# A change to a kernel

A Trainium2 kernel in raw Bass. Each change is traced through the code before it is run; then its result is given, and at the end why.

## The inputs

From the reference program:

~~~python
kernel_name = 'mk_adaln_d2_jaxref_r8_c28d15'
~~~

The reference program's inputs, by name, type and shape:

~~~text
L0_attn_x: float32 [16, 256, 128]
L0_attn_Wg: float32 [1, 128]
L0_attn_bg: float32 [1]
L0_attn_Wout: float32 [128, 128]
L0_attn_bout: float32 [128]
L0_ffn_m1: float32 [128, 64]
L0_ffn_m2: float32 [64, 8, 64]
L0_ffn_mb: float32 [8, 64]
L0_ffn_w1: float32 [128, 8, 64]
L0_ffn_w2: float32 [64, 8, 128]
L0_ffn_b2: float32 [128]
L0_c: float32 [16, 128]
L0_wmod: float32 [128, 768]
L1_attn_wq: float32 [1024, 128]
L1_attn_wk: float32 [1024, 128]
L1_attn_wv: float32 [1024, 128]
L1_attn_wo: float32 [128, 1024]
L1_ffn_U1: float32 [128, 32]
L1_ffn_V1: float32 [32, 512]
L1_ffn_b1: float32 [512]
L1_ffn_U2: float32 [512, 32]
L1_ffn_V2: float32 [32, 128]
L1_ffn_b2: float32 [128]
L1_c: float32 [16, 128]
L1_wmod: float32 [128, 768]
~~~

## The kernel

This version passes the check below. Parts that the changes do not touch are left out, as marked.

~~~python
from contextlib import ExitStack
import numpy as np
import concourse.bass as bass
from concourse import mybir
ALU = mybir.AluOpType
ACT = mybir.ActivationFunctionType
AX_X = mybir.AxisListType.X
F32 = mybir.dt.float32
F32R = mybir.dt.float32r
BF16 = mybir.dt.bfloat16
P = 128
B, T, D = 16, 256, 128
NT = T // P
TILES = B * NT
F = 512
FC = F // P
GROUPS, PICK = 8, 64
H, DH = 16, 64
HALF = DH // 2
PAIRS = H // 2
EPS = 1e-5
ROOT_STEPS = 12
ROWS = F + 3 * D
ROWS_SPLIT = 8
SWAP = [(i + 16) % 32 for i in range(32)]
TURN_AT = 2
V_AT = PAIRS - 4
WIDE = 4
class Signal:
    def __init__(self, ctx, nc, name, per_batch):
        self.sem = ctx.enter_context(nc.semaphore(name))
        self.per = per_batch
    def nth(self, t, n):
        return t * self.per + (self.per + n)
    def before(self, t, n):
        return t * self.per + n
def program(nc, a, out):
    ctx = ExitStack()
    with ctx:
        def sb(name, shape, dt=F32):
            return ctx.enter_context(nc.sbuf_tensor(name, shape, dt))
        def sem(name):
            return ctx.enter_context(nc.semaphore(name))
        signals = []
        def sig(name, per):
            signals.append(Signal(ctx, nc, name, per))
            return signals[-1]
        bank = [ctx.enter_context(nc.psum_tensor(f"bank{i}", [P, 512], F32)) for i in range(8)]
        x = sb("x", [P, TILES, D])
# ... lines 50 to 111 left out
        gate_hi, gate_lo, gate_a, gate_b = (
            r[0:B, i, :].rearrange("b (l k d) -> b l k d", l=2, k=2) for r in (rope_a, rope_b) for i in range(2))
        nmax = sb("nmax", [P, 4, NT])
        rsum = sb("rsum", [P, 4, NT])
        inv = sb("inv", [P, 4, NT])
        qk = gates0[:, 0:2048].rearrange("p (b a t) -> p b a t", b=4, a=2)
        oT = gates0[:, 2048:2560].rearrange("p (b t) -> p b t", b=2)
        probs = hid_flat[:, 0:1536].rearrange("p (b k) -> p b k", b=4)
        probsT = hid_flat[:, 1536:3072].rearrange("p (b k) -> p b k", b=4)
        s_x = sem("x_loaded")
        s_mod = sem("modulation_weights_loaded")
        s_const = sem("constants_loaded")
        s_rows = sem("bias_rows_spread")
        s_w = [sem(f"attention_weights_loaded_{i}") for i in range(2)]
        s_out = sem("output_stored")
        pre_v = sem("prologue_vector")
        pre_s = sem("prologue_scalar")
        pre_t = sem("prologue_tensor")
        x_stats = sem("input_statistics")
        w_split = sem("attention_weight_split")
        w_in_split = sem("feed_forward_weight_split")
        st_v = sem("rstd_vector_step")
        st_s = sem("rstd_root")
        def phase(tag, **counts):
            return {k: sig(f"{tag}_{k}", v) for k, v in counts.items()}
        L1 = phase("scan", xn=WIDE, xT=WIDE, h=WIDE, z=WIDE, g=WIDE, keep=WIDE, gh=WIDE, scanned=WIDE,
                   y=WIDE, gated=WIDE, x=WIDE, stats=WIDE)
        L2 = phase("pick", xn=1, xT=1, h=1, hi=1, lo=1, logits=2, top=2, hits=2, hitsT_ps=1, hitsT=1,
                   first=1, picked=2, hidden=1, hid=2, y=1, gated=1, x=1, stats=1)
        L3 = phase("attn", xn=1, xT=1, h=1, hi=1, lo=1, v_ps=4, v=4, qk_ps=PAIRS, swapped=PAIRS, mul=PAIRS,
                   mul2=PAIRS, rope=PAIRS, s=H, nmax=H, exp=H, inv=PAIRS, scaled=H, pT_ps=H, pT=H,
                   oT_ps=PAIRS, oT=PAIRS, y_add=PAIRS, gated=1, x=1, stats=1)
        L3["y"] = L3["y_add"]
        L4 = phase("gelu", xn=WIDE, xT=WIDE, h=WIDE, up=WIDE, act=WIDE * FC, y=WIDE, gated=WIDE, x=WIDE)
        MODS = [(cT, a["cT"]), (wmod, a["wmod"])]
        CONSTS = [
            (ident, a["ident"]), (wg, a["wg"]), (woutT, a["woutT"]), (rows, a["rows"]),
            (m1T, a["m1T"]), (m2, a["m2"]), (u1T, a["u1T"]), (v1, a["v1"]), (u2T, a["u2T"]), (v2, a["v2"]),
            (first, a["first"]), (causal, a["causal"]),
            (w2, a["w2"]), (b1, a["b1"]), (rope_tab, a["rope"]), (woT, a["woT"]),
        ]
        def full(tensor):
            return tensor[tuple(slice(None) for _ in tensor.shape)]
        block = ctx.enter_context(nc.Block())
        @block.sync
        def _(sp):
            for s in signals:
                sp.sem_inc(s.sem, s.per)
            for dst, src in MODS:
                sp.dma_start(full(dst), src).then_inc(s_mod, 16)
            for i in range(2):
# ... lines 163 to 176 left out
        N_CONST = 16 * (len(CONSTS) + 2)
        def row_tiles(t):
            return x[:, bass.ds(t * NT, NT), :]
        def ahead(t, n):
            return not isinstance(t, int) or t + n < B
        def started(t, n):
            return not isinstance(t, int) or t >= n
        def neighbours(t, p):
            return t + p // PAIRS, p % PAIRS
        @block.vector
        def _(dve):
            dve.memset(ones3[:, :], 1.0).then_inc(pre_v, 1)
            dve.memset(inv[:, :, :], 1.0).then_inc(pre_v, 1)
            dve.wait_ge(pre_s, 1)
            dve.tensor_tensor(silu[:, :, :], cT[:, :, :], silu_e[:, :, :], ALU.mult).then_inc(pre_v, 1)
            dve.wait_ge(s_const, N_CONST)
            for i in range(3):
# ... lines 194 to 199 left out
            for l in range(2):
                for k in range(4):
                    dve.tensor_scalar(modT[:, l, k, :], bank[0][:, (l * 4 + k) * B:(l * 4 + k + 1) * B],
                                      float(k % 2), None, ALU.add).then_inc(pre_v, 1)
            raw = bank[1][0:B, :].rearrange("b (l k d) -> b l k d", l=2, k=2)
            dve.tensor_copy(gate_row[:, :, :, :], raw).then_inc(pre_v, 1)
            dve.wait_ge(pre_v, 17)
            dve.tensor_scalar(gate_hi, gate_row[:, :, :, :], 0.25, None, ALU.max).then_inc(pre_v, 1)
            dve.tensor_scalar(gate_lo, gate_row[:, :, :, :], -0.25, None, ALU.min).then_inc(pre_v, 1)
            dve.wait_ge(pre_v, 19)
            def flat(t):
                return t.rearrange("b l k d -> b (l k d)")
            dve.scalar_tensor_tensor(out=flat(gate_a), in0=flat(gate_row[:, :, :, :]), scalar=0.0,
                                     in1=flat(gate_hi), op0=ALU.is_ge, op1=ALU.mult).then_inc(pre_v, 1)
            dve.scalar_tensor_tensor(out=flat(gate_b), in0=flat(gate_row[:, :, :, :]), scalar=0.0,
                                     in1=flat(gate_lo), op0=ALU.is_lt, op1=ALU.mult).then_inc(pre_v, 1)
            dve.wait_ge(pre_v, 21)
            dve.tensor_tensor(flat(gate_row[:, :, :, :]), flat(gate_a), flat(gate_b), ALU.add).then_inc(pre_v, 1)
# ... lines 218 to 221 left out
            def finish_rstd(n):
                done = [ROOT_STEPS * n]
                def then(ins, wait=True):
                    ins.then_inc(st_v, 1)
                    done[0] += 1
                    if wait:
                        dve.wait_ge(st_v, done[0])
                then(dve.tensor_tensor(apart[:, :], stats[:, :, 1], stats[:, :, 4], ALU.subtract), False)
                then(dve.tensor_tensor(mean[:, :], stats[:, :, 1], stats[:, :, 4], ALU.add), False)
                then(dve.tensor_tensor(var[:, :], stats[:, :, 2], stats[:, :, 5], ALU.add))
                then(dve.scalar_tensor_tensor(out=apart[:, :], in0=apart[:, :], scalar=0.25, in1=apart[:, :],
                                              op0=ALU.mult, op1=ALU.mult), False)
                then(dve.tensor_scalar(var[:, :], var[:, :], 1.0 / D, EPS, ALU.mult, ALU.add))
                then(dve.tensor_scalar(mean[:, :], mean[:, :], 0.5, None, ALU.mult), False)
                then(dve.tensor_tensor(var[:, :], var[:, :], apart[:, :], ALU.add))
                dve.wait_ge(st_s, n + 1)
                then(dve.reciprocal(rstd[:, :], root[:, :]))
                then(dve.tensor_tensor(newton[:, :], var[:, :], rstd[:, :], ALU.mult))
                then(dve.tensor_tensor(newton[:, :], newton[:, :], rstd[:, :], ALU.mult))
                then(dve.tensor_scalar(newton[:, :], newton[:, :], -0.5, 1.5, ALU.mult, ALU.add))
                then(dve.tensor_tensor(rstd[:, :], rstd[:, :], newton[:, :], ALU.mult))
                assert done[0] == ROOT_STEPS * (n + 1)
            def normalise(S, t, w, row, nth):
                dve.wait_ge(S["xT"].sem, S["xT"].before(t, nth))
                for j in range(NT):
                    i = row * NT + j
                    last = dve.tensor_scalar(
                        xn[:, w, j, :], x[:, bass.ds(i, 1), :].rearrange("p o d -> p (o d)"),
                        mean[:, bass.ds(i, 1)], rstd[:, bass.ds(i, 1)], ALU.subtract, ALU.mult)
                last.then_inc(S["xn"].sem, 1)
            def modulate(S, t, w, row, nth, psum, l, k):
                dve.wait_ge(S["xT"].sem, S["xT"].nth(t, nth))
                dve.tensor_scalar(hT[:, w, :], psum[:, 0:T], modT[:, l, 2 * k + 1, bass.ds(row, 1)],
                                  modT[:, l, 2 * k, bass.ds(row, 1)], ALU.mult, ALU.add).then_inc(S["h"].sem, 1)
            def add_gated(S, t, w, row, nth, psum, l, k, with_stats=True, y=None):
                dve.wait_ge(S["y"].sem, S["y"].nth(t, y or nth))
                gate_bc = gate[:, l, k, bass.ds(row, 1), :].to_broadcast([P, NT, D])
                dve.tensor_tensor(step[:, w, :, :], psum.rearrange("p (j d) -> p j d", j=NT), gate_bc, ALU.mult)\
                   .then_inc(S["gated"].sem, 1)
                dve.wait_ge(S["gated"].sem, S["gated"].nth(t, nth))
                dve.tensor_tensor(row_tiles(row), row_tiles(row), step[:, w, :, :], ALU.add).then_inc(S["x"].sem, 1)
                if not with_stats:
                    return
                dve.wait_ge(S["x"].sem, S["x"].nth(t, nth))
                for j in range(NT):
                    i = row * NT + j
                    last = dve.bn_stats(stats[:, bass.ds(i, 1), :].rearrange("p o s -> p (o s)"),
                                        x[:, bass.ds(i, 1), :].rearrange("p o d -> p (o d)"))
                last.then_inc(S["stats"].sem, 1)
            def scan_ahead(t):
                for w in range(WIDE):
                    normalise(L1, t, w, t * WIDE + w, w + 1)
                for w in range(WIDE):
                    dve.wait_ge(L1["z"].sem, L1["z"].before(t, w + 1))
                    modulate(L1, t, w, t * WIDE + w, w + 1, bank[2 * w + 1], 0, 0)
            def scan_group(t, more):
                for w in range(WIDE):
                    dve.wait_ge(L1["g"].sem, L1["g"].nth(t, w + 1))
                    dve.wait_ge(L1["scanned"].sem, L1["scanned"].before(t, w + 1))
                    dve.tensor_scalar(keep[:, w, :], g[:, w, :], -1.0, 1.0, ALU.mult, ALU.add)\
                       .then_inc(L1["keep"].sem, 1)
                    dve.tensor_tensor(gh[:, w, :], g[:, w, :], hT[:, w, :], ALU.mult).then_inc(L1["gh"].sem, 1)
                    dve.wait_ge(L1["keep"].sem, L1["keep"].nth(t, w + 1))
                    dve.wait_ge(L1["gh"].sem, L1["gh"].nth(t, w + 1))
                    dve.wait_ge(L1["y"].sem, L1["y"].before(t, w + 1))
                    dve.tensor_tensor_scan(scanned[:, w, :], keep[:, w, :], gh[:, w, :], 0.0,
                                           ALU.mult, ALU.add).then_inc(L1["scanned"].sem, 1)
                if more:
                    scan_ahead(t + 1)
                for w in range(WIDE):
                    add_gated(L1, t, w, t * WIDE + w, w + 1, bank[2 * w][:, 0:T], 0, 0)
            finish_rstd(0)
            dve.wait_ge(pre_v, 16)
# ... lines 295 to 299 left out
            def find_hits(t, j):
                groups = bank[1 + j][:, :].rearrange("p (g k) -> p g k", g=GROUPS)
                dve.wait_ge(L2["logits"].sem, L2["logits"].nth(t, j + 1))
                dve.wait_ge(L2["hitsT_ps"].sem, L2["hitsT_ps"].before(t, 1))
                dve.tensor_reduce(top[:, j, :], groups, AX_X, ALU.max).then_inc(L2["top"].sem, 1)
                dve.wait_ge(L2["top"].sem, L2["top"].nth(t, j + 1))
                dve.tensor_tensor(hits[:, j, :].rearrange("p (g k) -> p g k", g=GROUPS), groups,
                                  top[:, j, :].unsqueeze(2).to_broadcast([P, GROUPS, PICK]),
                                  ALU.is_ge).then_inc(L2["hits"].sem, 1)
            def pick_row(t, par):
                if ahead(t, 1):
                    for j in range(NT):
                        find_hits(t + 1, j)
                for c2 in range(2):
                    dve.wait_ge(L2["hidden"].sem, L2["hidden"].nth(t, 1))
                    dve.wait_ge(L2["picked"].sem, L2["picked"].nth(t, c2 + 1))
                    if started(t, 2):
                        dve.wait_ge(L2["y"].sem, L2["y"].before(t - 1, 1))
                    dve.scalar_tensor_tensor(
                        out=hid[:, par, 2 * c2:2 * c2 + 2, :].rearrange("p c t -> p (c t)"),
                        in0=bank[6 + c2][:, :], scalar=0.0,
                        in1=picked[:, 2 * c2:2 * c2 + 2, :].rearrange("p c t -> p (c t)"),
                        op0=ALU.max, op1=ALU.mult).then_inc(L2["hid"].sem, 1)
                if ahead(t, 3):
                    normalise(L2, t + 3, 1 - par, t + 3, 1)
                if started(t, 1):
                    add_gated(L2, t - 1, 1 - par, t - 1, 1, bank[0][:, 0:T], 0, 1)
            finish_rstd(1)
            for t in range(3):
                normalise(L2, t, t % 2, t, 1)
            for j in range(NT):
                find_hits(0, j)
            pick_row(0, 0)
            pick_row(1, 1)
            with dve.Fori(1, B // 2 - 2) as i:
                pick_row(2 * i, 0)
                pick_row(2 * i + 1, 1)
            for t in range(B - 4, B):
                pick_row(t, t % 2)
            add_gated(L2, B - 1, 1, B - 1, 1, bank[0][:, 0:T], 0, 1)
            dve.wait_ge(L2["stats"].sem, L2["stats"].nth(B - 1, 1))
            def rotate_swap(t, p):
                dve.wait_ge(L3["qk_ps"].sem, L3["qk_ps"].nth(t, p + 1))
                was = neighbours(t - 1, p + PAIRS - 2)
                dve.wait_ge(L3["rope"].sem, L3["rope"].nth(was[0], was[1] + 1))
                dve.stream_shuffle(rope_s[:, p % 2, :], bank[p % 2][:, :], SWAP).then_inc(L3["swapped"].sem, 1)
            def rotate_cos(t, p):
                dve.tensor_tensor(rope_a[:, p % 2, :], bank[p % 2][:, :],
                                  rope_tab[:, 0:2, :].rearrange("p a t -> p (a t)"), ALU.mult)\
                   .then_inc(L3["mul"].sem, 1)
            def row_max(t, h):
                s = bank[2 + h % 2]
                dve.wait_ge(L3["s"].sem, L3["s"].nth(t, h + 1))
                was = t - 1 + (h + H - 4) // H, (h + H - 4) % H
                dve.wait_ge(L3["exp"].sem, L3["exp"].nth(was[0], was[1] + 1))
                dve.tensor_reduce(nmax[:, h % 4, 0:1], s[:, 0:P], AX_X, ALU.max, negate=True)
                dve.tensor_reduce(nmax[:, h % 4, 1:2], s[:, P:3 * P], AX_X, ALU.max, negate=True)\
                   .then_inc(L3["nmax"].sem, 1)
            def divide(t, p):
                pair = slice(2 * p % 4, 2 * p % 4 + 2)
                dve.wait_ge(L3["exp"].sem, L3["exp"].nth(t, 2 * p + 2))
                dve.reciprocal(inv[:, pair, :], rsum[:, pair, :]).then_inc(L3["inv"].sem, 1)
                dve.wait_ge(L3["inv"].sem, L3["inv"].nth(t, p + 1))
                for h in (2 * p, 2 * p + 1):
                    b = h % 4
                    dve.tensor_scalar(probs[:, b, 0:P], probs[:, b, 0:P], inv[:, b, 0:1], None, ALU.mult)
                    dve.tensor_scalar(probs[:, b, P:3 * P], probs[:, b, P:3 * P], inv[:, b, 1:2], None, ALU.mult)\
                       .then_inc(L3["scaled"].sem, 1)
            def turn_tiles(t, behind):
                dve.wait_ge(L3["lo"].sem, L3["lo"].before(t, 1))
                dve.wait_ge(L3["xT"].sem, L3["xT"].nth(t, 1))
                if behind:
                    dve.wait_ge(L3["pT"].sem, L3["pT"].nth(t - 1, 2 * TURN_AT + 2))
                for j in range(NT):
                    last = dve.tensor_scalar(hT[:, 0, j * P:(j + 1) * P], bank[4 + j][:, 3 * P:4 * P],
                                             modT[:, 1, 1, bass.ds(t, 1)], modT[:, 1, 0, bass.ds(t, 1)],
                                             ALU.mult, ALU.add)
                last.then_inc(L3["h"].sem, 1)
            def attend_row(t, par, more, start=False):
                def later(n):
                    row, pair = neighbours(t, p + n)
                    return [(row, pair)] if (more if p + n >= PAIRS else not start) else []
                for p in range(PAIRS):
                    for row, pair in later(1):
                        row_max(row, 2 * pair)
                    for row, pair in later(2):
                        rotate_cos(row, pair)
                    if more and p == TURN_AT - 1:
                        normalise(L3, t + 1, 0, t + 1, 1)
                    for row, pair in later(1):
                        row_max(row, 2 * pair + 1)
                    for row, pair in later(3):
                        rotate_swap(row, pair)
                    for row, pair in later(1):
                        divide(row, pair)
                    if not start and p == 0 and started(t, 1):
                        add_gated(L3, t - 1, 0, t - 1, 1, bank[7][:, 0:T], 1, 0, y=PAIRS)
                    if more and p == TURN_AT:
                        turn_tiles(t + 1, not start)
            finish_rstd(2)
            attend_row(-1, 1, True, start=True)
            attend_row(0, 0, True)
            attend_row(1, 1, True)
            with dve.Fori(1, B // 2 - 1) as i:
                attend_row(2 * i, 0, True)
                attend_row(2 * i + 1, 1, True)
            attend_row(B - 2, 0, True)
            attend_row(B - 1, 1, False)
            add_gated(L3, B - 1, 0, B - 1, 1, bank[7][:, 0:T], 1, 0, y=PAIRS)
            dve.wait_ge(L3["stats"].sem, L3["stats"].nth(B - 1, 1))
            def gelu_ahead(t):
                for w in range(WIDE):
                    normalise(L4, t, w, t * WIDE + w, w + 1)
            def gelu_group(t, more):
                for w in range(WIDE):
                    dve.wait_ge(L4["up"].sem, L4["up"].before(t, w + 1))
                    modulate(L4, t, w, t * WIDE + w, w + 1, bank[4 + w], 1, 1)
                if more:
                    gelu_ahead(t + 1)
                for w in range(WIDE):
                    add_gated(L4, t, w, t * WIDE + w, w + 1, bank[4 + w][:, 0:T], 1, 1, with_stats=False)
            finish_rstd(3)
            gelu_ahead(0)
# ... lines 423 to 426 left out
        def _(act):
# ... lines 428 to 444 left out
            def roots(n):
                act.wait_ge(st_v, ROOT_STEPS * n + 7)
                act.activation(root[:, :], var[:, :], ACT.Sqrt).then_inc(st_s, 1)
# ... lines 448 to 454 left out
            def modulate_split(t, par):
                act.wait_ge(L2["xT"].sem, L2["xT"].nth(t, 1))
                act.wait_ge(L2["lo"].sem, L2["lo"].before(t, 1))
                act.wait_ge(L2["hidden"].sem, L2["hidden"].before(t - 1, 1))
                shift, scale = modT[:, 0, 2, bass.ds(t, 1)], modT[:, 0, 3, bass.ds(t, 1)]
                act.activation(hT[:, 0, :], bank[0][:, 0:T], ACT.Identity, bias=shift, scale=scale)\
                   .then_inc(L2["h"].sem, 1)
                act.activation(h_hi[:, par, :], bank[0][:, 0:T], ACT.Identity, bias=shift, scale=scale)\
                   .then_inc(L2["hi"].sem, 1)
            def pick_row(t, par):
                act.wait_ge(L2["hitsT_ps"].sem, L2["hitsT_ps"].nth(t, 1))
                act.wait_ge(L2["first"].sem, L2["first"].before(t, 1))
                act.activation(hitsT[:, :, :].rearrange("p c t -> p (c t)"), bank[3][:, :].bitcast(BF16), ACT.Copy)\
                   .then_inc(L2["hitsT"].sem, 1)
                if ahead(t, 2):
                    modulate_split(t + 2, par)
                act.wait_ge(L2["first"].sem, L2["first"].nth(t, 1))
                for c2 in range(2):
                    act.wait_ge(L2["hid"].sem, L2["hid"].before(t, c2 + 1))
                    act.activation(picked[:, 2 * c2:2 * c2 + 2, :].rearrange("p c t -> p (c t)"),
                                   bank[4 + c2][:, :], ACT.Relu).then_inc(L2["picked"].sem, 1)
# ... lines 476 to 486 left out
            def v_out(t, u, par):
                act.wait_ge(L3["v_ps"].sem, L3["v_ps"].nth(t, u + 1))
                act.activation(val[:, par, u // 2, (u % 2) * 512:(u % 2 + 1) * 512], bank[u % 2][:, :], ACT.Copy)\
                   .then_inc(L3["v"].sem, 1)
            def probs_out(t, h):
                act.wait_ge(L3["pT_ps"].sem, L3["pT_ps"].nth(t, h + 1))
                was = neighbours(t - 1, h // 2 + PAIRS - 2)
                act.wait_ge(L3["oT_ps"].sem, L3["oT_ps"].nth(was[0], was[1] + 1))
                act.activation(probsT[:, h % 4, :], bank[4 + h % 2][:, 0:3 * P], ACT.Copy)\
                   .then_inc(L3["pT"].sem, 1)
            def exps(t, h):
                s = bank[2 + h % 2]
                act.wait_ge(L3["nmax"].sem, L3["nmax"].nth(t, h + 1))
                was = t - 1 + (h + H - 4) // H, (h + H - 4) % H
                act.wait_ge(L3["pT_ps"].sem, L3["pT_ps"].nth(was[0], was[1] + 1))
                act.activation(probs[:, h % 4, 0:P], s[:, 0:P], ACT.Exp, bias=nmax[:, h % 4, 0:1],
                               accum_out=rsum[:, h % 4, 0:1])
                act.activation(probs[:, h % 4, P:3 * P], s[:, P:3 * P], ACT.Exp, bias=nmax[:, h % 4, 1:2],
                               accum_out=rsum[:, h % 4, 1:2]).then_inc(L3["exp"].sem, 1)
            def heads_out(t, p):
                act.wait_ge(L3["oT_ps"].sem, L3["oT_ps"].nth(t, p + 1))
                was = neighbours(t - 1, p + PAIRS - 2)
                act.wait_ge(L3["y_add"].sem, L3["y_add"].nth(was[0], was[1] + 1))
                act.activation(oT[:, p % 2, :], bank[6][:, 0:T], ACT.Copy).then_inc(L3["oT"].sem, 1)
            def round_h(t, par):
                act.wait_ge(L3["h"].sem, L3["h"].nth(t, 1))
                act.wait_ge(L3["qk_ps"].sem, L3["qk_ps"].before(t, 1))
                act.activation(h_hi[:, par, :], hT[:, 0, :], ACT.Copy).then_inc(L3["hi"].sem, 1)
            def attend_row(t, par, more, start=False):
                for p in range(PAIRS):
                    if not start:
                        if p >= 1:
                            heads_out(t, p - 1)
                        elif started(t, 1):
                            heads_out(t - 1, PAIRS - 1)
                    if more and p == TURN_AT + 1:
                        round_h(t + 1, 1 - par)
                    for side in range(2):
                        if not start:
                            probs_out(t, 2 * p + side)
                        if not start and p + 1 < PAIRS:
                            exps(t, 2 * p + 2 + side)
                        if more and p == PAIRS - 1:
                            exps(t + 1, side)
                    if more and p >= V_AT:
                        v_out(t + 1, p - V_AT, 1 - par)
            attend_row(-1, 1, True, start=True)
            attend_row(0, 0, True)
            attend_row(1, 1, True)
            with act.Fori(1, B // 2 - 1) as i:
                attend_row(2 * i, 0, True)
                attend_row(2 * i + 1, 1, True)
            attend_row(B - 2, 0, True)
            attend_row(B - 1, 1, False)
            heads_out(B - 1, PAIRS - 1)
            roots(3)
            with act.Fori(0, B // WIDE) as t:
                for w in range(WIDE):
                    act.wait_ge(L4["y"].sem, L4["y"].before(t, w + 1))
                    act.wait_ge(L4["up"].sem, L4["up"].nth(t, w + 1))
                    for c in range(FC):
                        act.activation(hid[:, w, c, :], bank[2 * (w % 2) + c // 2][:, (c % 2) * T:(c % 2 + 1) * T],
                                       ACT.Gelu_apprx_tanh, bias=b1[:, c:c + 1]).then_inc(L4["act"].sem, 1)
        @block.gpsimd
        def _(pool):
# ... lines 552 to 566 left out
            with pool.Fori(0, B // 2) as i:
                for par in range(2):
# ... lines 569 to 571 left out
                    pool.tensor_tensor(h_lo[:, par, :], hT[:, 0, :], h_hi[:, par, :].bitcast(F32), ALU.subtract)\
                        .then_inc(L2["lo"].sem, 1)
            def rope(t, p):
                pool.wait_ge(L3["swapped"].sem, L3["swapped"].nth(t, p + 1))
                pool.tensor_tensor(rope_b[:, p % 2, :], rope_s[:, p % 2, :],
                                   rope_tab[:, 2:4, :].rearrange("p a t -> p (a t)"), ALU.mult)\
                    .then_inc(L3["mul2"].sem, 1)
                pool.wait_ge(L3["mul2"].sem, L3["mul2"].nth(t, p + 1))
                pool.wait_ge(L3["mul"].sem, L3["mul"].nth(t, p + 1))
                was = neighbours(t - 1, p + PAIRS - 4)
                pool.wait_ge(L3["s"].sem, L3["s"].nth(was[0], 2 * was[1] + 2))
                pool.tensor_tensor(qk[:, p % 4, :, :].rearrange("p a t -> p (a t)"), rope_a[:, p % 2, :],
                                   rope_b[:, p % 2, :], ALU.add).then_inc(L3["rope"].sem, 1)
            def split_h(t, par):
                pool.wait_ge(L3["h"].sem, L3["h"].nth(t, 1))
                pool.wait_ge(L3["hi"].sem, L3["hi"].nth(t, 1))
                pool.tensor_tensor(h_lo[:, par, :], hT[:, 0, :], h_hi[:, par, :].bitcast(F32), ALU.subtract)\
                    .then_inc(L3["lo"].sem, 1)
            def attend_row(t, par, more, start=False):
                for p in range(PAIRS):
                    if more and p == TURN_AT + 1:
                        split_h(t + 1, 1 - par)
                    if not start and p + 3 < PAIRS:
                        rope(t, p + 3)
                    if more and p + 3 >= PAIRS:
                        rope(t + 1, p + 3 - PAIRS)
            attend_row(-1, 1, True, start=True)
            attend_row(0, 0, True)
# ... lines 600 to 606 left out
        def _(pe):
# ... lines 608 to 625 left out
            for n in range(B):
# ... lines 627 to 635 left out
                last.then_inc(pre_t, 1)
            def to_d_major(S, t, w, nth, psum):
                pe.wait_ge(S["xn"].sem, S["xn"].nth(t, nth))
                for j in range(NT):
                    last = pe.transpose(psum[:, j * P:(j + 1) * P], xn[:, w, j, :], ident[:, :])
                last.then_inc(S["xT"].sem, 1)
            def bias(psum, k):
                return pe.matmul(psum, ones3[:, :], rows3[:, F + k * D:F + (k + 1) * D], start=False, stop=True)
            def scan_ahead(t):
                for w in range(WIDE):
                    pe.wait_ge(L1["g"].sem, L1["g"].before(t, w + 1))
                    to_d_major(L1, t, w, w + 1, bank[2 * w + 1])
            def scan_group(t, more):
                for w in range(WIDE):
                    pe.wait_ge(L1["h"].sem, L1["h"].nth(t, w + 1))
                    pe.matmul(bank[2 * w + 1][:, 0:T], wg[:, 0:1].to_broadcast([P, P]), hT[:, w, :],
                              start=True, stop=True).then_inc(L1["z"].sem, 1)
                for w in range(WIDE):
# ... lines 654 to 659 left out
                    last.then_inc(L1["y"].sem, 1)
                if more:
                    scan_ahead(t + 1)
            pe.wait_ge(pre_s, 1 + 3 + B)
# ... lines 664 to 668 left out
            def find_logits(t, par):
                pe.wait_ge(L2["hi"].sem, L2["hi"].nth(t, 1))
                pe.wait_ge(L2["lo"].sem, L2["lo"].nth(t, 1))
                for j in range(NT):
                    tok = slice(j * P, (j + 1) * P)
                    ps = bank[1 + j][:, :]
                    pe.wait_ge(L2["hits"].sem, L2["hits"].before(t, j + 1))
                    pe.matmul(ps, h_hi[:, par, tok], w_in_hi[:, 0:F], start=True, stop=False)
                    pe.matmul(ps, h_hi[:, par, tok], w_in_lo[:, 0:F], start=False, stop=False)
                    pe.matmul(ps, h_lo[:, par, tok], w_in_hi[:, 0:F], start=False, stop=False)
                    pe.matmul(ps, ones3[:, :], rows3[:, 0:F], start=False, stop=True)\
                      .then_inc(L2["logits"].sem, 1)
            def find_hidden(t, par):
                pe.wait_ge(L2["hid"].sem, L2["hid"].before(t, 2))
                for c in range(FC):
                    f = slice(F + c * P, F + (c + 1) * P)
                    ps = bank[6 + c // 2][:, (c % 2) * T:(c % 2 + 1) * T]
                    pe.matmul(ps, w_in_hi[:, f], h_hi[:, par, :], start=True, stop=False)
                    pe.matmul(ps, w_in_hi[:, f], h_lo[:, par, :], start=False, stop=False)
                    last = pe.matmul(ps, w_in_lo[:, f], h_hi[:, par, :], start=False, stop=True)
                last.then_inc(L2["hidden"].sem, 1)
            def pick_row(t, par):
                hits_ps = bank[3][:, :].bitcast(BF16)
                pe.wait_ge(L2["hitsT"].sem, L2["hitsT"].before(t, 1))
                for j in range(NT):
                    pe.wait_ge(L2["hits"].sem, L2["hits"].nth(t, j + 1))
                    for c in range(FC):
                        last = pe.transpose(hits_ps[:, c * T + j * P:c * T + (j + 1) * P],
                                            hits[:, j, c * P:(c + 1) * P], ident_bf[:, :])
                last.then_inc(L2["hitsT_ps"].sem, 1)
                if started(t, 2):
                    pe.wait_ge(L2["gated"].sem, L2["gated"].before(t - 1, 1))
                if ahead(t, 2):
                    to_d_major(L2, t + 2, par, 1, bank[0])
                if ahead(t, 1):
                    find_logits(t + 1, 1 - par)
                pe.wait_ge(L2["hitsT"].sem, L2["hitsT"].nth(t, 1))
                pe.wait_ge(L2["picked"].sem, L2["picked"].before(t, 2))
                for c in range(FC):
                    last = pe.matmul(bank[4 + c // 2][:, (c % 2) * T:(c % 2 + 1) * T], first_bf[:, :],
                                     hitsT[:, c, :], start=True, stop=True)
                last.then_inc(L2["first"].sem, 1)
                if started(t, 1):
                    feed_out(t - 1, 1 - par, t + 2)
                if ahead(t, 1):
                    find_hidden(t + 1, 1 - par)
            def feed_out(t, par, turned):
                turned = turned if ahead(turned, 0) else B - 1
                pe.wait_ge(L2["hi"].sem, L2["hi"].nth(turned, 1))
                pe.wait_ge(L2["hid"].sem, L2["hid"].nth(t, 2))
                for j in range(NT):
                    ps = bank[0][:, j * P:(j + 1) * P]
                    for c in range(FC):
                        pe.matmul(ps, hid[:, par, c, j * P:(j + 1) * P], w2[:, c, :], start=(c == 0), stop=False)
                    last = bias(ps, 1)
                last.then_inc(L2["y"].sem, 1)
            to_d_major(L2, 0, 0, 1, bank[0])
            pe.wait_ge(L2["hi"].sem, L2["hi"].nth(0, 1))
            to_d_major(L2, 1, 1, 1, bank[0])
            pe.wait_ge(w_in_split, 5)
            pe.wait_ge(L2["hi"].sem, L2["hi"].nth(1, 1))
            find_logits(0, 0)
            find_hidden(0, 0)
            pick_row(0, 0)
            pick_row(1, 1)
            with pe.Fori(1, B // 2 - 2) as i:
                pick_row(2 * i, 0)
                pick_row(2 * i + 1, 1)
            for t in range(B - 4, B):
                pick_row(t, t % 2)
            pe.wait_ge(L2["gated"].sem, L2["gated"].nth(B - 2, 1))
            feed_out(B - 1, 1, B - 1)
            def project_v(t, u, par):
                tok = slice(u // 2 * P, (u // 2 + 1) * P)
                cols = slice((u % 2) * 512, (u % 2 + 1) * 512)
                if u == 0:
                    pe.wait_ge(L3["lo"].sem, L3["lo"].nth(t, 1))
                was = neighbours(t - 1, u + V_AT + 2)
                pe.wait_ge(L3["mul"].sem, L3["mul"].nth(was[0], was[1] + 1))
                ps = bank[u % 2][:, :]
                pe.matmul(ps, h_hi[:, par, tok], w_hi[:, 2, cols], start=True, stop=False)
                pe.matmul(ps, h_hi[:, par, tok], w_lo[:, 2, cols], start=False, stop=False)
                pe.matmul(ps, h_lo[:, par, tok], w_hi[:, 2, cols], start=False, stop=True)\
                  .then_inc(L3["v_ps"].sem, 1)
            def project(t, p, par):
                was = neighbours(t - 1, p + PAIRS - 2)
                pe.wait_ge(L3["mul"].sem, L3["mul"].nth(was[0], was[1] + 1))
                if p < 4:
                    pe.wait_ge(L3["v"].sem, L3["v"].nth(t, p + 1))
                cols = slice(p * P, (p + 1) * P)
                for i in range(2):
                    ps = bank[p % 2][:, i * T:(i + 1) * T]
                    pe.matmul(ps, w_hi[:, i, cols], h_hi[:, par, :], start=True, stop=False)
                    pe.matmul(ps, w_hi[:, i, cols], h_lo[:, par, :], start=False, stop=False)
                    last = pe.matmul(ps, w_lo[:, i, cols], h_hi[:, par, :], start=False, stop=True)
                last.then_inc(L3["qk_ps"].sem, 1)
            def scores(t, h):
                p, side = h // 2, slice((h % 2) * DH, (h % 2 + 1) * DH)
                pe.wait_ge(L3["rope"].sem, L3["rope"].nth(t, p + 1))
                was = t - 1 + (h + H - 2) // H, (h + H - 2) % H
                pe.wait_ge(L3["exp"].sem, L3["exp"].nth(was[0], was[1] + 1))
                s = bank[2 + h % 2]
                q, k = qk[side, p % 4, 0, :], qk[side, p % 4, 1, :]
                pe.matmul(s[:, 0:P], q[:, 0:P], k[:, 0:P], start=True, stop=False)
                pe.matmul(s[:, 0:P], ident_bf[:, :], causal_bf[:, :], start=False, stop=True)
                pe.matmul(s[:, P:3 * P], q[:, P:T], k[:, :], start=True, stop=False)
                pe.matmul(s[:, 2 * P:3 * P], ident_bf[:, :], causal_bf[:, :], start=False, stop=True)\
                  .then_inc(L3["s"].sem, 1)
            def transpose_probs(t, h):
                pe.wait_ge(L3["scaled"].sem, L3["scaled"].nth(t, h + 1))
                was = t - 1 + (h + H - 2) // H, (h + H - 2) % H
                pe.wait_ge(L3["pT"].sem, L3["pT"].nth(was[0], was[1] + 1))
                for blk in range(3):
                    cols = slice(blk * P, (blk + 1) * P)
                    last = pe.transpose(bank[4 + h % 2][:, cols], probs[:, h % 4, cols], ident[:, :])
                last.then_inc(L3["pT_ps"].sem, 1)
            def transpose_tiles(t):
                pe.wait_ge(L3["xn"].sem, L3["xn"].nth(t, 1))
                for j in range(NT):
                    last = pe.transpose(bank[4 + j][:, 3 * P:4 * P], xn[:, 0, j, :], ident[:, :])
                last.then_inc(L3["xT"].sem, 1)
            def weigh(t, p, par):
                if p == 0:
                    pe.wait_ge(L3["v"].sem, L3["v"].nth(t, 4))
                was = neighbours(t - 1, p + PAIRS - 1)
                pe.wait_ge(L3["oT"].sem, L3["oT"].nth(was[0], was[1] + 1))
                pe.wait_ge(L3["pT"].sem, L3["pT"].nth(t, 2 * p + 2))
                for kt in range(NT):
                    for h in (2 * p, 2 * p + 1):
                        side = slice((h % 2) * DH, (h % 2 + 1) * DH)
                        last = pe.matmul(bank[6][side, kt * P:T], val[:, par, kt, h * DH:(h + 1) * DH],
                                         probsT[:, h % 4, 2 * kt * P:(2 + kt) * P], start=(kt == 0), stop=(kt == 1),
                                         skip_group_check=True)
                last.then_inc(L3["oT_ps"].sem, 1)
            def project_out(t, p):
                pe.wait_ge(L3["oT"].sem, L3["oT"].nth(t, p + 1))
                if p == 0:
                    pe.wait_ge(L3["gated"].sem, L3["gated"].before(t, 1))
                for j in range(NT):
                    last = pe.matmul(bank[7][:, j * P:(j + 1) * P], oT[:, p % 2, j * P:(j + 1) * P], woT[:, p, :],
                                     start=(p == 0 and j == 0), stop=(p == PAIRS - 1), skip_group_check=True)
                last.then_inc(L3["y_add"].sem, 1)
            def attend_row(t, par, more, start=False):
                for p in range(PAIRS):
                    if more and p == TURN_AT + 1 and not start:
                        pe.wait_ge(L3["h"].sem, L3["h"].nth(t + 1, 1))
                    for side in range(2):
                        if not start and p + 1 < PAIRS:
                            scores(t, 2 * p + 2 + side)
                        if more and p == PAIRS - 1:
                            scores(t + 1, side)
                        if more and p == TURN_AT and side == 0:
                            transpose_tiles(t + 1)
                        if not start:
                            transpose_probs(t, 2 * p + side)
                    if not start and p + 3 < PAIRS:
                        project(t, p + 3, par)
                    if more and p + 3 >= PAIRS:
                        project(t + 1, p + 3 - PAIRS, 1 - par)
                    if more and p >= V_AT:
                        project_v(t + 1, p - V_AT, 1 - par)
                    if not start:
                        if p >= 1:
                            project_out(t, p - 1)
                        elif started(t, 1):
                            project_out(t - 1, PAIRS - 1)
                        weigh(t, p, par)
            pe.wait_ge(w_split, 6)
            attend_row(-1, 1, True, start=True)
            attend_row(0, 0, True)
            attend_row(1, 1, True)
            with pe.Fori(1, B // 2 - 1) as i:
                attend_row(2 * i, 0, True)
                attend_row(2 * i + 1, 1, True)
# ... lines 843 to 845 left out
            def gelu_ahead(t):
                for w in range(WIDE):
                    pe.wait_ge(L4["gated"].sem, L4["gated"].before(t, w + 1))
                    to_d_major(L4, t, w, w + 1, bank[4 + w])
            def up(t, w):
                pe.wait_ge(L4["h"].sem, L4["h"].nth(t, w + 1))
                if w >= 2:
                    pe.wait_ge(L4["act"].sem, L4["act"].nth(t, FC * (w - 1)))
                else:
                    pe.wait_ge(L4["act"].sem, L4["act"].before(t, FC * (w + 3)))
                for c in range(FC):
                    last = pe.matmul(bank[2 * (w % 2) + c // 2][:, (c % 2) * T:(c % 2 + 1) * T],
                                     uv1[:, c * P:(c + 1) * P], hT[:, w, :], start=True, stop=True)
                last.then_inc(L4["up"].sem, 1)
            def down(t, w):
                pe.wait_ge(L4["act"].sem, L4["act"].nth(t, FC * (w + 1)))
                for j in range(NT):
                    ps = bank[4 + w][:, j * P:(j + 1) * P]
                    for c in range(FC):
                        pe.matmul(ps, hid[:, w, c, j * P:(j + 1) * P], uv2[:, c, :], start=(c == 0), stop=False)
                    last = bias(ps, 2)
                last.then_inc(L4["y"].sem, 1)
# ... lines 868 to 875 left out
def constants():
    inv_freq = (1.0 / np.float32(10000.0) ** (np.arange(0, DH, 2, dtype=np.float32) / np.float32(DH))).astype(np.float32)
    angle = np.outer(np.arange(T, dtype=np.float32), inv_freq).astype(np.float32)
    cos, sin = np.cos(angle).T, np.sin(angle).T
    lo, hi = slice(0, HALF // 2), slice(HALF // 2, HALF)
    cos4 = np.concatenate([cos[lo], cos[lo], cos[hi], cos[hi]] * 2)
    sin4 = np.concatenate([-sin[lo], sin[lo], -sin[hi], sin[hi]] * 2)
    scale = np.float32(DH ** -0.5)
    rope = np.stack([cos4 * scale, cos4, sin4 * scale, sin4], axis=1).astype(np.float32)
    i = np.arange(P)
    causal = np.where(i[None, :] > i[:, None], np.float32(-1e30), np.float32(0))
    same = (i[:, None] // PICK == i[None, :] // PICK) & (i[:, None] < i[None, :])
    first = np.eye(P, dtype=np.float32) - 2 * same.astype(np.float32)
    return {"ident": np.eye(P, dtype=np.float32), "causal": causal.astype(np.float32), "first": first, "rope": rope}
def kernel(**inputs):
    import numpy as _np
# ... lines 892 to 895 left out
    def paired(w):
        return w.reshape(H, 2, 2, HALF // 2, D).transpose(0, 2, 1, 3, 4).reshape(H * DH, D)
    wq, wk, wv = i["L1_attn_wq"], i["L1_attn_wk"], i["L1_attn_wv"]
    arrays = {
# ... lines 900 to 904 left out
        "woutT": i["L0_attn_Wout"].T,
        "rows": _np.concatenate([i["L0_ffn_mb"].reshape(F), i["L0_attn_bout"], i["L0_ffn_b2"], i["L1_ffn_b2"]])[None],
        "m1T": i["L0_ffn_m1"].T,
        "m2": i["L0_ffn_m2"].reshape(DH, F),
# ... lines 909 to 921 left out
    args = {k[3:-5]: nc.dram_tensor(k, v.shape, _mybir.dt.from_np(v.dtype), kind="ExternalInput").ap()
            for k, v in arrays.items()}
    out = nc.dram_tensor("out_0_dram", (P, TILES, D), F32, kind="ExternalOutput").ap()
    program(nc, args, out)
    r = _run(nc, [arrays], core_ids=[0])
    got = r.results[0]["out_0_dram"]
    return _np.ascontiguousarray(_np.asarray(got).transpose(1, 0, 2).reshape(B, T, D))
~~~

## The check

Each version is built for the chip and then run in the instruction-level simulator with its race detector on. The run must end, and the outputs must be finite and agree with the reference within bounds. A version can fail by a data race, a semaphore race, a deadlock, NaN or inf, wrong values, a read of memory that it has not written, or a refusal by the build. The simulator fills memory that was never written with NaN and refuses most reads of bytes that still belong to an earlier tile.

## Change 1, to the kernel above

~~~diff
--- before.py
+++ after.py
@@ -253,21 +253,26 @@
                 dve.wait_ge(S["xT"].sem, S["xT"].nth(t, nth))
                 dve.tensor_scalar(hT[:, w, :], psum[:, 0:T], modT[:, l, 2 * k + 1, bass.ds(row, 1)],
                                   modT[:, l, 2 * k, bass.ds(row, 1)], ALU.mult, ALU.add).then_inc(S["h"].sem, 1)
-            def add_gated(S, t, w, row, nth, psum, l, k, with_stats=True, y=None):
+            def apply_gate(S, t, w, row, nth, psum, l, k, y=None):
                 dve.wait_ge(S["y"].sem, S["y"].nth(t, y or nth))
                 gate_bc = gate[:, l, k, bass.ds(row, 1), :].to_broadcast([P, NT, D])
                 dve.tensor_tensor(step[:, w, :, :], psum.rearrange("p (j d) -> p j d", j=NT), gate_bc, ALU.mult)\
                    .then_inc(S["gated"].sem, 1)
+            def add_step(S, t, w, row, nth):
                 dve.wait_ge(S["gated"].sem, S["gated"].nth(t, nth))
                 dve.tensor_tensor(row_tiles(row), row_tiles(row), step[:, w, :, :], ALU.add).then_inc(S["x"].sem, 1)
-                if not with_stats:
-                    return
+            def new_stats(S, t, row, nth):
                 dve.wait_ge(S["x"].sem, S["x"].nth(t, nth))
                 for j in range(NT):
                     i = row * NT + j
                     last = dve.bn_stats(stats[:, bass.ds(i, 1), :].rearrange("p o s -> p (o s)"),
                                         x[:, bass.ds(i, 1), :].rearrange("p o d -> p (o d)"))
                 last.then_inc(S["stats"].sem, 1)
+            def add_gated(S, t, w, row, nth, psum, l, k, with_stats=True, y=None):
+                apply_gate(S, t, w, row, nth, psum, l, k, y)
+                add_step(S, t, w, row, nth)
+                if with_stats:
+                    new_stats(S, t, row, nth)
             def scan_ahead(t):
                 for w in range(WIDE):
                     normalise(L1, t, w, t * WIDE + w, w + 1)
@@ -338,10 +343,11 @@
                 pick_row(t, t % 2)
             add_gated(L2, B - 1, 1, B - 1, 1, bank[0][:, 0:T], 0, 1)
             dve.wait_ge(L2["stats"].sem, L2["stats"].nth(B - 1, 1))
-            def rotate_swap(t, p):
+            def rotate_ready(t, p):
                 dve.wait_ge(L3["qk_ps"].sem, L3["qk_ps"].nth(t, p + 1))
                 was = neighbours(t - 1, p + PAIRS - 2)
                 dve.wait_ge(L3["rope"].sem, L3["rope"].nth(was[0], was[1] + 1))
+            def rotate_swap(t, p):
                 dve.stream_shuffle(rope_s[:, p % 2, :], bank[p % 2][:, :], SWAP).then_inc(L3["swapped"].sem, 1)
             def rotate_cos(t, p):
                 dve.tensor_tensor(rope_a[:, p % 2, :], bank[p % 2][:, :],
@@ -355,10 +361,14 @@
                 dve.tensor_reduce(nmax[:, h % 4, 0:1], s[:, 0:P], AX_X, ALU.max, negate=True)
                 dve.tensor_reduce(nmax[:, h % 4, 1:2], s[:, P:3 * P], AX_X, ALU.max, negate=True)\
                    .then_inc(L3["nmax"].sem, 1)
-            def divide(t, p):
+            def divide(t, p, swap):
                 pair = slice(2 * p % 4, 2 * p % 4 + 2)
+                for row, other in swap:
+                    rotate_ready(row, other)
                 dve.wait_ge(L3["exp"].sem, L3["exp"].nth(t, 2 * p + 2))
                 dve.reciprocal(inv[:, pair, :], rsum[:, pair, :]).then_inc(L3["inv"].sem, 1)
+                for row, other in swap:
+                    rotate_swap(row, other)
                 dve.wait_ge(L3["inv"].sem, L3["inv"].nth(t, p + 1))
                 for h in (2 * p, 2 * p + 1):
                     b = h % 4
@@ -382,18 +392,27 @@
                 for p in range(PAIRS):
                     for row, pair in later(1):
                         row_max(row, 2 * pair)
-                    for row, pair in later(2):
-                        rotate_cos(row, pair)
+                    if not start:
+                        for row, pair in later(2):
+                            rotate_cos(row, pair)
                     if more and p == TURN_AT - 1:
                         normalise(L3, t + 1, 0, t + 1, 1)
                     for row, pair in later(1):
                         row_max(row, 2 * pair + 1)
-                    for row, pair in later(3):
-                        rotate_swap(row, pair)
                     for row, pair in later(1):
-                        divide(row, pair)
-                    if not start and p == 0 and started(t, 1):
-                        add_gated(L3, t - 1, 0, t - 1, 1, bank[7][:, 0:T], 1, 0, y=PAIRS)
+                        divide(row, pair, later(3))
+                    if start and p < PAIRS - 1:
+                        for row, pair in later(3):
+                            rotate_ready(row, pair)
+                            rotate_cos(row, pair)
+                            rotate_swap(row, pair)
+                    if not start and started(t, 1):
+                        if p == 0:
+                            apply_gate(L3, t - 1, 0, t - 1, 1, bank[7][:, 0:T], 1, 0, y=PAIRS)
+                        if p == 1:
+                            add_step(L3, t - 1, 0, t - 1, 1)
+                        if p == 3:
+                            new_stats(L3, t - 1, t - 1, 1)
                     if more and p == TURN_AT:
                         turn_tiles(t + 1, not start)
             finish_rstd(2)
@@ -519,8 +538,6 @@
                             heads_out(t, p - 1)
                         elif started(t, 1):
                             heads_out(t - 1, PAIRS - 1)
-                    if more and p == TURN_AT + 1:
-                        round_h(t + 1, 1 - par)
                     for side in range(2):
                         if not start:
                             probs_out(t, 2 * p + side)
@@ -528,6 +545,8 @@
                             exps(t, 2 * p + 2 + side)
                         if more and p == PAIRS - 1:
                             exps(t + 1, side)
+                        if more and p == TURN_AT + 1 and side == 0:
+                            round_h(t + 1, 1 - par)
                     if more and p >= V_AT:
                         v_out(t + 1, p - V_AT, 1 - par)
             attend_row(-1, 1, True, start=True)
@@ -752,6 +771,7 @@
                   .then_inc(L3["v_ps"].sem, 1)
             def project(t, p, par):
                 was = neighbours(t - 1, p + PAIRS - 2)
+                pe.wait_ge(L3["swapped"].sem, L3["swapped"].nth(was[0], was[1] + 1))
                 pe.wait_ge(L3["mul"].sem, L3["mul"].nth(was[0], was[1] + 1))
                 if p < 4:
                     pe.wait_ge(L3["v"].sem, L3["v"].nth(t, p + 1))
@@ -810,8 +830,6 @@
                 last.then_inc(L3["y_add"].sem, 1)
             def attend_row(t, par, more, start=False):
                 for p in range(PAIRS):
-                    if more and p == TURN_AT + 1 and not start:
-                        pe.wait_ge(L3["h"].sem, L3["h"].nth(t + 1, 1))
                     for side in range(2):
                         if not start and p + 1 < PAIRS:
                             scores(t, 2 * p + 2 + side)
@@ -819,6 +837,8 @@
                             scores(t + 1, side)
                         if more and p == TURN_AT and side == 0:
                             transpose_tiles(t + 1)
+                        if more and p == TURN_AT + 1 and side == 0 and not start:
+                            pe.wait_ge(L3["h"].sem, L3["h"].nth(t + 1, 1))
                         if not start:
                             transpose_probs(t, 2 * p + side)
                     if not start and p + 3 < PAIRS:
~~~

### Trace

1. Hunks in diff order.
- `add_gated` is split into `apply_gate` (`y`, `gated`, `step`), `add_step` (`gated`, `x`) and `new_stats` (`x`, `stats`).
- The two waits of `rotate_swap` (`qk_ps`, `rope`) move into `rotate_ready`.
- `divide` takes a `swap` list: `rotate_ready` comes before the reciprocal and `rotate_swap` between it and the `inv` wait. This touches `rope_s`, banks 0/1 and `swapped`.
- DVE `attend_row`: the usual `rotate_cos` runs only when not `start`. In `start`, for p < 7, the order is ready, cos, swap. The gate work is spread over p = 0, 1, 3.
- ACT `round_h` moves from before the `side` loop to the end of side 0 at p = 3.
- PE `project` gains a wait on `swapped`.
- PE wait on `h` moves behind `scores` of side 0 at p = 3.

2. The split of `add_gated`. Other callers get the same parts in the old order. In attention, `apply_gate` stays at p = 0, so `gated`, which frees bank 7 for `project_out`, rises at its old place. `add_step` at p = 1 waits `gated.nth(t-1, 1)`, and `new_stats` at p = 3 waits `x.nth(t-1, 1)`. `step[:, 0]` is next written at p = 0 of the following row, after `add_step` on the same queue; the `x` wait at p = 3 shows it complete. `normalise(L3, t + 1, ...)` reads another row of `x`, and its mean and rstd came from `finish_rstd(2)`. Row 14 is finished inside `attend_row(15)`, row 15 by the closing `add_gated`. Counts stay at one per row.

3. Which pairs get cos and swap in the first row? With `start`, `later(n)` is empty while p + n < 8. `later(3)` gives (0,0) at p = 5, (0,1) at p = 6, (0,2) at p = 7. The new `start` branch takes p = 5 and 6. At p = 7, `divide(0, 0, [(0,2)])` does the swap of (0,2), and `attend_row(0, ...)` at p = 0 does `rotate_cos` of (0,2). Every pair is covered once, with `rotate_ready` ahead of its first write to `rope_a` or `rope_s`.

4. Steady order on DVE: swap of pair q inside `divide` at trip q-3, cos of q at trip q-2. So swap precedes cos, and `mul` comes after `swapped`, as before. In `start`, for (0,0) and (0,1), the order is reversed:
`rotate_cos(row, pair)` then `rotate_swap(row, pair)`.
Both read `bank[p % 2]`. For these two pairs, `mul` no longer says that the shuffle has read the bank. Every PE wait on `mul` that frees bank 0 or 1 must be gone through.

5. Waiter one, `project(0, p)`. p = 0: `was` = (-1,6), values met by the initial increment of 8. p = 1: (-1,7), likewise. p = 2: (0,0), now `swapped >= 9` and `mul >= 9`. p = 3: (0,1), both >= 10. The added line covers those.

6. Waiter two, `project_v(0, u)`, which writes `bank[u % 2]` and waits only
`pe.wait_ge(L3["mul"].sem, L3["mul"].nth(was[0], was[1] + 1))` with `was = neighbours(t - 1, u + V_AT + 2)`.
u = 0: (-1,6). u = 1: (-1,7). Neither bank has a real reader yet apart from the ACT copy. u = 2: neighbours(-1, 8) = (0,0), `mul >= 9`. u = 3: neighbours(-1, 9) = (0,1), `mul >= 10`.
PE order in `start`: p = 4 `project_v(0,0)` bank 0; p = 5 `project(0,0)` bank 0, `project_v(0,1)` bank 1; p = 6 `project(0,1)` bank 1, `project_v(0,2)` bank 0; p = 7 scores, `project(0,2)` bank 0, `project_v(0,3)` bank 1.
So `project_v(0,2)` overwrites bank 0 with the data of `project(0,0)` in it, having waited for the cos of (0,0) but not for its shuffle.

7. Does anything else order the shuffle of (0,0) before `project_v(0,2)`? PE waits between `project(0,0)` and that write: `project_v(0,1)` on `mul` 8; `project(0,1)` on `swapped` 8, `mul` 8 and `v.nth(0, 2)`. The `v` increment comes from ACT's `v_out(0,1)`, which waits only on `v_ps`; ACT's earlier work in this row is `round_h` and `v_out(0,0)`, older than `project(0,0)`. `swapped` 9 is first awaited by Pool's `rope(0,0)`, whose `rope` increment PE meets in `scores(0,0)` at p = 7, after `project_v(0,2)`. `project(0,2)`'s wait on `swapped` 9 also stands at p = 7. `lo` is awaited only at u = 0. No path closes it: `mul` reaches 9 when the cos ends, while `stream_shuffle` of bank 0 is the next DVE instruction.
Access pair: TensorE write of `bank[0][:, :]`, all partitions, against the VectorE read of the same bytes. The Trainium skill's PSUM page says the hardware does not arbitrate between engines on one bank and quadrant, and asks for semaphore guarding.

8. The same for `project_v(0,3)`: bank 1, `mul` 10, while the shuffle of (0,1) follows its cos. Before it PE waits `swapped` 9 in `project(0,2)` and `rope(0,0)` in `scores`, neither of which implies `swapped` 10. A second unordered pair.

9. How likely is overlap in time? PE still has `project_v(0,1)`, the ACT copy and `project(0,1)` between the two accesses, and DVE is idle there, so the shuffle may often finish in time. That is timing, not an order; a detector of unordered accesses needs no overlap.

10. Steady `project_v(t+1, u)`: (t,6), (t,7), (t+1,0), (t+1,1) all have swap before cos on DVE, so `mul` carries both, as in the earlier version. The gap is confined to the first row.

11. Deadlock question for the moved waits. ACT at p = 3: `probs_out(t,6)` needs `transpose_probs(t,6)`, which PE issues after `h(t+1)`. That `h` comes from `turn_tiles` at DVE p = 2, which needs `xT(t+1)` (PE p = 2) and `pT(t,6)` (`probs_out(t,5)`, ACT p = 2). `exps(t,8)` needs `scores(t,8)`, now ahead of PE's wait, and `row_max(t,8)`, at DVE p = 3. Then `round_h` runs and Pool's `split_h` follows; the next `rope(t,6)` is needed only by `scores(t,12)` and later. No cycle.
PE writes bank 2 in `scores(t,8)` while DVE reads banks 4 and 5 in `turn_tiles`, so the banks are distinct; the `h` wait still precedes `transpose_probs(t,6)` into bank 4.

12. `divide` with swap: at DVE p = 2, `rotate_ready(t,5)` needs `project(t,5)` at PE p = 2, which needs `swapped` and `mul` of (t,3), done at p = 0 and p = 1, and `scaled` for head 5, done by `divide(t,2)` at p = 1. `rope(t,3)` is Pool's work at p = 0. This closes. `inv` is read only after its own wait.

13. Weighing: the splits, the moved waits and the counts hold. What remains is the `start` branch turning cos and swap round, with the guard added only to `project`. The first fault met is `project_v(0,2)` against the shuffle of (0,0) on bank 0, then bank 1 likewise. The forecast is a data race; the doubt is only whether the check demands real overlap in time.

Verdict before the run: it fails with a data race (chance of passing: 14 in 100).

### Result

The version failed with a data race.

~~~text
PsumBankConflict: PSUM bank conflict (core 0): PE WRITE(bank0) and the earlier DVE READ(bank0) both use PSUM bank 0, partitions 0-31, and nothing orders them: the earlier instruction is DVE instruction #448 and engine PE is only synchronized with DVE instructions through #447.
Prior Instruction I-1184 : DVE StreamShuffle out=[dt.float32@stage_set+1024:[[2048, 128], [1, 512]]] in=[dt.float32@bank0_set:[[512, 128], [1, 512]]] mask=(16, 17, 18, 19, 20, 21, 22, 23, 24, 25, 26, 27, 28, 29, 30, 31, 0, 1, 2, 3, 4, 5, 6, 7, 8, 9, 10, 11, 12, 13, 14, 15)  update:S[attn_swapped]++1
Current Instruction I-5420 :  PE Matmult wait:S[attn_mul]>=9 out=[dt.float32@bank0_set:[[512, 128], [1, 512]]] in=[dt.float32r@w_hi_set+2048:[[3072, 128], [1, 512]], dt.float32r@h_hi_set+128:[[512, 128], [1, 128]]] start_tensor_calc=True stop_tensor_calc=False tile_size=(128, 128) tile_position=(0, 0) 
~~~

## Trying a fix

Steps 6 and 7 found it: PE instruction I-5420, waiting `attn_mul` >= 9, is the first matmul of `project_v(0, 2)`, and I-1184, DVE #448, the shuffle of (0,0). The cos, #447, is all that `mul` covers. `project_v` needs a `swapped` wait, which mends step 8's bank 1 too.

~~~diff
--- before.py
+++ after.py
@@ -764,4 +764,5 @@
                     pe.wait_ge(L3["lo"].sem, L3["lo"].nth(t, 1))
                 was = neighbours(t - 1, u + V_AT + 2)
+                pe.wait_ge(L3["swapped"].sem, L3["swapped"].nth(was[0], was[1] + 1))
                 pe.wait_ge(L3["mul"].sem, L3["mul"].nth(was[0], was[1] + 1))
                 ps = bank[u % 2][:, :]
~~~

With `swapped` at 9 and 10 awaited beside `mul`, `project_v(0, 2)` and `project_v(0, 3)` follow both readers of their banks. Those shuffles stand at trips 5 and 6 and need only earlier projections; in later rows the shuffle already precedes the cos, so no wait cycle appears. All `swapped` increments after the initial 8 come from DVE in order. The remaining risk is a fault elsewhere in the spread gate work or the moved `h` waits, hidden so far. Chance of passing: 90 in 100.

The patched version passed the check.

The run confirms that the printed kernel with this line passes the whole check; the patched version was not run on a chip. The patch cures the fault: both early bank overwrites now follow their shuffles. In later rows the wait adds no order, since `mul` already implies the shuffle there. It keeps every part of the change and gives up only the unsafe overlap in the first row. The printed code shows no other place to mend.

## Why change 1 failed

The rule comes from the message, which refuses unordered accesses of two engines to one bank and quadrant, and from the Trainium skill's PSUM page: the hardware neither arbitrates nor stalls on a bank. Before the change, DVE's queue held each pair's shuffle ahead of its cos, so `mul` covered both reads. A chip can be harmed if the two overlap (a collision) or if the write comes before the read (overwritten projections). How often the timing allows either was not measured.

The trace in hindsight. The forecast was right and reached the reported cause; steps 6 and 7 decided it. Step 11 is wrong that `rope(t, 6)` is needed only by `scores(t, 12)` and later: `rotate_ready(t + 1, 0)` also waits for it, at DVE p = 5; no cycle comes of it.

The result settles the doubt that step 13 leaves open, as step 9 had said: the checker refused on missing order and named no overlap in time. Step 8's second pair, bank 1 with `mul` 10, was not reached by the failing run. The code supports it, and the patched version lacks it, since the same new line then waits for `swapped` 10.

The failing run stopped too early to test steps 11 and 12. The patched version ran to the end with the moved waits and the spread gate work in place, which agrees with steps 2, 11 and 12, though no run tested those parts alone. No deciding step rested on left-out lines.

To carry over. When a change swaps the order of two readers of one PSUM bank, list every writer that waits on only one reader's semaphore as proof that both are done. A guard added to one such writer (`project`) covers another on the same queue (`project_v`) only where it stands earlier there and already waits for the read in question; here the wait for `swapped` 9 in `project(0, 2)` comes after `project_v(0, 2)`.
